# A change to a kernel

A Trainium2 kernel in raw Bass. Each change is traced through the code before it is run; then its result is given, and at the end why.

## The inputs

From the reference program:

~~~python
kernel_name = 'mk_dlrm_tower_d1_rec_r8_ca6f78'
~~~

The reference program's inputs, by name, type and shape:

~~~text
r_dense_features: float32 [2048, 128]
ids: int32 [2048, 26]
tbl_0: float32 [1000, 128]
tbl_1: float32 [12500, 128]
tbl_2: float32 [1250, 128]
tbl_3: float32 [125000, 128]
tbl_4: float32 [1250, 128]
tbl_5: float32 [1250, 128]
tbl_6: float32 [1250, 128]
tbl_7: float32 [1000, 128]
tbl_8: float32 [1000, 128]
tbl_9: float32 [12500, 128]
tbl_10: float32 [1000, 128]
tbl_11: float32 [1250, 128]
tbl_12: float32 [1250, 128]
tbl_13: float32 [1250, 128]
tbl_14: float32 [1250, 128]
tbl_15: float32 [1000, 128]
tbl_16: float32 [1250, 128]
tbl_17: float32 [12500, 128]
tbl_18: float32 [12500, 128]
tbl_19: float32 [1250, 128]
tbl_20: float32 [1250, 128]
tbl_21: float32 [1250, 128]
tbl_22: float32 [1000, 128]
tbl_23: float32 [1000, 128]
tbl_24: float32 [1250, 128]
tbl_25: float32 [1250, 128]
W_top1: float32 [607, 512]
b_top1: float32 [512]
W_top2: float32 [512, 256]
b_top2: float32 [256]
W_top3: float32 [256, 1]
~~~

## The kernel

This version passes the check below.

~~~python
from contextlib import ExitStack
import concourse.bass as bass
from concourse import mybir
F32 = mybir.dt.float32
F32R = mybir.dt.float32r
I32 = mybir.dt.int32
ALU = mybir.AluOpType
ACT = mybir.ActivationFunctionType
P = 128
D = 128
QUAD = 32
J = P // QUAD
BANK = 512
BLOCK = 4
E_RING = 10
X_SLOTS = 2
HOT_RING = 4
GATHER_GROUP = 4
HOT_TABLES = [3, 7, 7, 7]
ONE_HOT_ROWS = 1000
ALONE = 0
GROUPS = [4, 4, 4, 4]
def runs(positions):
    out = []
    for i, x in enumerate(positions):
        if out and x == out[-1][1] + out[-1][2]:
            out[-1][2] += 1
        else:
            out.append([i, x, 1])
    return out
def dlrm_kernel(nc, dense, ids, id_columns, tables, w1, b1, w2, b2, w3, out):
    B = dense.shape[0]
    TILES = B // P
    F = len(tables)
    V = F + 1
    PAIRS = V * (V - 1) // 2
    N1, N2 = w2.shape
    M1, M2 = N1 // P, N2 // P
    CH = 3
    PC = PAIRS // CH
    assert PC * CH == PAIRS and PC <= P and sum(GROUPS) == TILES and B == P * TILES
    hot = [f for f in range(F) if tables[f].shape[0] == ONE_HOT_ROWS]
    KR = 125
    KC = ONE_HOT_ROWS // KR
    NH = max(HOT_TABLES)
    BLOCKS = TILES // BLOCK
    assert len(hot) >= NH and len(HOT_TABLES) == BLOCKS
    units = [(n, i) for n in range(BLOCKS) for i in range(HOT_TABLES[n])]
    units_to = [sum(HOT_TABLES[:n]) for n in range(BLOCKS + 1)]
    UNITS = len(units)
    first_unit = [units.index(next(x for x in units if x[1] == i)) for i in range(NH)]
    members = []
    for t in range(TILES):
        arrive = [0] + [f + 1 for f in range(F) if f not in hot[:HOT_TABLES[t // BLOCK]]]
        members.append([arrive[g:g + GATHER_GROUP] for g in range(0, len(arrive), GATHER_GROUP)])
    group_at = [sum(len(m) for m in members[:t]) for t in range(TILES)]
    ring_rows = [0] * E_RING
    gathers_by = []
    for k, m in enumerate(m for tile in members for m in tile):
        ring_rows[k % E_RING] += len(m) - (0 in m)
        gathers_by.append(ring_rows[k % E_RING])
    XW = P * V
    PAD = QUAD - V
    first_pair = [g * (V - 1) - g * (g - 1) // 2 for g in range(V)]
    g_first = [sum(GROUPS[:g]) for g in range(len(GROUPS))]
    g_last = [g_first[g] + GROUPS[g] - 1 for g in range(len(GROUPS))]
    group_of = [g for g, w in enumerate(GROUPS) for _ in range(w)]
    STEPS = UNITS * KC
    def steps_before(t):
        n, k = divmod(t, BLOCK)
        here, then = units_to[min(n + 1, BLOCKS)] * KC, units_to[min(n + 2, BLOCKS)] * KC
        return here + (then - here) * k // BLOCK
    BURSTS = 4
    FILLS = [range(r, min(r + J, V - 1)) for r in range(0, V - 1, J)]
    rows_of = lambda g: [("rows", g, r) for r in FILLS]
    pairs_of = lambda g: [("pairs", g, c) for c in range(CH)]
    layer1_of = lambda g: [("layer1", g, m) for m in range(M1)]
    layer2_of = lambda g: [("layer2", g, m) for m in range(M2)]
    layer3_of = lambda g: [("layer3", g, 0)]
    after = {(t, i): [] for t in range(TILES) for i in range(BURSTS)}
    before = {t: [] for t in range(TILES + 1)}
    for g, e in enumerate(g_last):
        left = TILES - 1 - e
        if left >= 4:
            after[e + 1, 0] += rows_of(g)[:4]
            after[e + 1, 1] += rows_of(g)[4:]
            after[e + 1, 2] += pairs_of(g)[:1]
            after[e + 1, 3] += pairs_of(g)[1:]
            if left > 4:
                places = [(e + 2, 0), (e + 2, 2), (e + 3, 0), (e + 3, 2), (e + 4, 0), (e + 4, 2), (e + 5, 3)]
            else:
                places = [(e + 2, 0), (e + 2, 1), (e + 2, 2), (e + 2, 3), (e + 3, 1), (e + 3, 2), (e + 3, 3)]
            for place, part in zip(places, layer1_of(g) + layer2_of(g) + layer3_of(g)):
                after[place].append(part)
        else:
            before[e + 1] += rows_of(g) + pairs_of(g) + layer1_of(g) + layer2_of(g) + layer3_of(g)
    def mixed(picks, others):
        out = []
        for n, piece in enumerate(others):
            out += picks[len(picks) * n // len(others):len(picks) * (n + 1) // len(others)] + [piece]
        return out if others else list(picks)
    def steps_after(t, i):
        s0, s1 = steps_before(t), steps_before(t + 1)
        return min(s1, s0 - (-(s1 - s0) // BURSTS) * (i + 1))
    def between(t, i):
        picks = [("pick", t, s) for s in range(steps_after(t, i - 1), steps_after(t, i))]
        turns = [("turn", t + 1, g) for g in range(2 * i, 2 * i + 2)
                 if t + 1 < TILES - ALONE and g < len(members[t + 1])]
        return mixed(picks, turns + after[t, i])
    def at_first():
        out = []
        for s in range(steps_before(0)):
            out.append(("pick", 0, s))
            out += [("turn", 0, g) for g in range(len(members[0]))
                    if s + 1 == steps_before(0) * (4 * len(members[0]) + 6 * (g + 1)) // (10 * len(members[0]))]
        return out
    def at_start_of(t):
        return before[t] + [("turn", t, g) for g in range(len(members[t]) if TILES - ALONE <= t < TILES else 0)]
    use_at = {}
    for t in range(TILES + 1):
        for piece in before[t] + [x for i in range(BURSTS) for x in after.get((t, i), [])]:
            use_at[piece] = len(use_at)
    ctx = ExitStack()
    with ctx:
        def sb(name, shape, dt=F32):
            return ctx.enter_context(nc.sbuf_tensor(name, shape, dt))
        def sem(name):
            return ctx.enter_context(nc.semaphore(name))
        ident = sb("ident", [P, P])
        ids_sb = sb("ids_sb", [P, TILES * F], I32)
        row_of_i = sb("row_of_i", [P, KC], I32)
        row_of = sb("row_of", [P, KC])
        rows_in = sb("rows_in", [P, E_RING, GATHER_GROUP, D])
        vecs = sb("vecs", [P, X_SLOTS, XW + PAD])
        tab_hi = sb("tab_hi", [P, NH, KC, D], F32R)
        tab_lo = sb("tab_lo", [P, NH, KC, D], F32R)
        id_rows = sb("id_rows", [P, 2, BANK], I32)
        hots = sb("hots", [P, HOT_RING, BANK], F32R)
        picked = sb("picked", [P, 2, NH, BANK])
        gram = sb("gram", [P, V - 1, BLOCK, QUAD])
        pairs_row = sb("pairs_row", [P, J, PAIRS])
        pairs_col = sb("pairs_col", [P, CH, BLOCK, J, QUAD])
        dense_col = sb("dense_col", [P, 2, BLOCK, P])
        w1_dense = sb("w1_dense", [P, 2, N1])
        w1_pairs = sb("w1_pairs", [P, CH, N1])
        w2_sb = sb("w2_sb", [P, M1, N2])
        w3_sb = sb("w3_sb", [P, M2])
        b1_sb = sb("b1_sb", [P, M1])
        b2_sb = sb("b2_sb", [P, M2])
        h1 = sb("h1", [P, M1, BANK])
        h2 = sb("h2", [P, M2, BANK])
        y_sb = sb("y_sb", [P, TILES])
        stage = [h1[:, 2 * s:2 * s + 2, :].rearrange("p a n -> p (a n)")[0:KR, 0:KC * D] for s in range(2)]
        turn_ps = ctx.enter_context(nc.psum_tensor("turn_ps", [P, BANK], F32))
        gram_ps = [ctx.enter_context(nc.psum_tensor(f"gram_ps{i}", [P, BANK], F32)) for i in range(2)]
        mlp_ps = [ctx.enter_context(nc.psum_tensor(f"mlp_ps{i}", [P, BANK], F32)) for i in range(2)]
        pick_ps = [ctx.enter_context(nc.psum_tensor(f"pick_ps{i}", [P, BANK], F32)) for i in range(2)]
        ids_ps = ctx.enter_context(nc.psum_tensor("ids_ps", [P, BANK], F32))
        ids_landed = sem("ids_landed")
        landed = [sem(f"landed{s}") for s in range(E_RING)]
        dense_landed = [sem(f"dense_landed{s}") for s in range(2)]
        table_landed = [sem(f"table_landed{s}") for s in range(2)]
        id_rows_landed = [sem(f"id_rows_landed{s}") for s in range(2)]
        weights_landed = sem("weights_landed")
        ident_ready = sem("ident_ready")
        row_of_made = sem("row_of_made")
        row_of_ready = sem("row_of_ready")
        pads_zero = sem("pads_zero")
        w1_added = sem("w1_added")
        table_hi = sem("table_hi")
        table_lo = sem("table_lo")
        turned = sem("turned")
        turn_taken = sem("turn_taken")
        vecs_ready = sem("vecs_ready")
        ids_shown = sem("ids_shown")
        hot_made = sem("hot_made")
        hot_used = sem("hot_used")
        pick_taken = sem("pick_taken")
        gram_done = sem("gram_done")
        gram_taken = sem("gram_taken")
        bank_full = [sem(f"bank_full{i}") for i in range(2)]
        bank_taken = [sem(f"bank_taken{i}") for i in range(2)]
        y_stored = sem("y_stored")
        WEIGHT_LOADS = 2 + CH + 4
        block = ctx.enter_context(nc.Block())
        def wait_taken(eng, number):
            eng.wait_ge(bank_taken[number % 2], number // 2 + 1)
        def slot_vecs(t):
            return vecs[:, t % X_SLOTS, 0:XW].rearrange("p (s v) -> p s v", v=V)
        def unit_ids(u):
            n, i = units[u]
            return id_columns[hot[i]:hot[i] + 1, n * BANK:(n + 1) * BANK].to_broadcast([P, BANK])
        def units_shown(t):
            return min(UNITS, -(-min(STEPS, steps_before(t + 1) + HOT_RING) // KC))
        @block.sync
        def _(sp):
            sp.dma_start(ids_sb[:, :], ids.rearrange("(p t) f -> p (t f)", t=TILES)).then_inc(ids_landed, 16)
            def load_dense(t):
                k = group_at[t]
                if k >= E_RING:
                    sp.wait_ge(turned, k - E_RING + 1)
                sp.dma_start(rows_in[:, k % E_RING, 0, :],
                             dense.rearrange("(p t) d -> t p d", t=TILES)[t]).then_inc(dense_landed[t % 2], 16)
            def load_ids(u):
                if u >= 2:
                    sp.wait_ge(ids_shown, u - 1)
                sp.dma_start(id_rows[:, u % 2, :], unit_ids(u)).then_inc(id_rows_landed[u % 2], 16)
            def load_table(i):
                if i >= 2:
                    sp.wait_ge(table_lo, i - 1)
                sp.dma_start(stage[i % 2], tables[hot[i]].rearrange("(p c) d -> p (c d)", c=KC)
                             ).then_inc(table_landed[i % 2], 16)
            def load_unit(u):
                for i in range(NH):
                    if first_unit[i] == u + 1:
                        load_table(i)
                load_ids(u)
            load_table(0)
            load_unit(0)
            load_unit(1)
            load_dense(0)
            load_dense(1)
            sp.dma_start(w1_dense[:, 0, :], w1[0:D, :]).then_inc(weights_landed, 16)
            sp.dma_start(w1_dense[:, 1, :], w1[D + PAIRS:2 * D + PAIRS, :]).then_inc(weights_landed, 16)
            for c in range(CH):
                sp.dma_start(w1_pairs[0:PC, c, :], w1[D + c * PC:D + (c + 1) * PC, :]).then_inc(weights_landed, 16)
            sp.dma_start(w2_sb[:, :, :], w2.rearrange("(k p) n -> p k n", p=P)).then_inc(weights_landed, 16)
            sp.dma_start(w3_sb[:, :], w3.rearrange("(k p) n -> p (k n)", p=P),
                         allow_slow_non_contiguous=True).then_inc(weights_landed, 16)
            sp.dma_start(b1_sb[:, :], b1.rearrange("(k p) -> p k", p=P),
                         allow_slow_non_contiguous=True).then_inc(weights_landed, 16)
            sp.dma_start(b2_sb[:, :], b2.rearrange("(k p) -> p k", p=P),
                         allow_slow_non_contiguous=True).then_inc(weights_landed, 16)
            for u in range(2, units_to[1]):
                load_unit(u)
            u = units_to[1]
            for t in range(TILES):
                while u < units_shown(t):
                    load_unit(u)
                    u += 1
                if t + 2 < TILES:
                    load_dense(t + 2)
            wait_taken(sp, use_at["layer3", len(GROUPS) - 1, 0])
            sp.dma_start(out.rearrange("(p t) n -> p (t n)", t=TILES), y_sb[:, :]).then_inc(y_stored, 16)
            sp.wait_ge(y_stored, 16)
        @block.gpsimd
        def _(pool):
            nc.gpsimd.memset(ident[:, :], 0.0).then_inc(row_of_made, 1)
            pool.wait_ge(row_of_made, 1)
            nc.gpsimd.affine_select(out=ident[:, :], in_=ident[:, :], compare_op=ALU.not_equal, fill=1.0, base=0,
                                    pattern=[[-1, P]], channel_multiplier=1).then_inc(ident_ready, 1)
            nc.gpsimd.iota(row_of_i[:, :], [[1, KC]], base=0, channel_multiplier=KC).then_inc(row_of_made, 1)
            pool.wait_ge(ids_landed, 16)
            for t in range(TILES):
                for g, group in enumerate(members[t]):
                    k = group_at[t] + g
                    if k >= E_RING:
                        pool.wait_ge(turned, k - E_RING + 1)
                    for i, pos in enumerate(group):
                        if pos == 0:
                            continue
                        f = pos - 1
                        nc.gpsimd.indirect_dma_start(
                            rows_in[:, k % E_RING, i, :], None, tables[f],
                            bass.IndirectOffsetOnAxis(ap=ids_sb[:, t * F + f:t * F + f + 1], axis=0),
                        ).then_inc(landed[k % E_RING], 16)
        @block.tensor
        def _(pe):
            def take_bank(number):
                if number >= 2:
                    wait_taken(pe, number - 2)
                return number % 2
            def turn(t, g):
                k = group_at[t] + g
                pe.wait_ge(landed[k % E_RING], 16 * gathers_by[k])
                if g == 0:
                    pe.wait_ge(dense_landed[t % 2], 16 * (t // 2 + 1))
                if k >= 1:
                    pe.wait_ge(turn_taken, k)
                for i in range(len(members[t][g])):
                    mm = nc.tensor.transpose(turn_ps[:, i * P:(i + 1) * P],
                                             rows_in[:, k % E_RING, i, :], ident[:, :])
                mm.then_inc(turned, 1)
            def pick(s):
                u, c = divmod(s, KC)
                i = units[u][1]
                if u == first_unit[i] and c == 0:
                    pe.wait_ge(table_lo, i + 1)
                    pe.wait_ge(table_hi, i + 1)
                if c == 0 and u >= 2:
                    pe.wait_ge(pick_taken, u - 1)
                pe.wait_ge(hot_made, s + 1)
                nc.tensor.matmul(pick_ps[u % 2][:, :], tab_hi[0:KR, i, c, :], hots[0:KR, s % HOT_RING, :],
                                 start=(c == 0), stop=False)
                nc.tensor.matmul(pick_ps[u % 2][:, :], tab_lo[0:KR, i, c, :], hots[0:KR, s % HOT_RING, :],
                                 start=False, stop=(c == KC - 1)).then_inc(hot_used, 1)
            def products(t, i):
                flat = vecs[:, t % X_SLOTS, :]
                h, q0 = divmod(i * QUAD // BURSTS, QUAD // 2)
                if i == 0:
                    pe.wait_ge(vecs_ready, t + 1)
                if t >= 1 and q0 == 0:
                    pe.wait_ge(gram_taken, 2 * (t - 1) + h + 1)
                for q in range(q0, q0 + QUAD // BURSTS):
                    for j in range(J):
                        s = QUAD * j + QUAD // 2 * h + q
                        mm = nc.tensor.matmul(gram_ps[h][QUAD * j:QUAD * (j + 1), q * V:(q + 1) * V],
                                              flat[:, s * V:s * V + QUAD], flat[:, s * V:(s + 1) * V],
                                              start=True, stop=True)
                if q == QUAD // 2 - 1:
                    mm.then_inc(gram_done, 1)
            def rows(g, fill):
                w = GROUPS[g] * QUAD
                if fill[0] == 0:
                    pe.wait_ge(gram_taken, 2 * (g_last[g] + 1))
                b = take_bank(use_at["rows", g, fill])
                for i, f in enumerate(fill):
                    mm = nc.tensor.transpose(mlp_ps[b][0:w, i * P:(i + 1) * P],
                                             gram[:, f, 0:GROUPS[g], :].rearrange("p k q -> p (k q)"), ident[:, :])
                mm.then_inc(bank_full[b], 1)
            def pairs(g, c):
                w = GROUPS[g] * QUAD
                if c == 0:
                    wait_taken(pe, use_at["rows", g, FILLS[-1]])
                b = take_bank(use_at["pairs", g, c])
                for j in range(J):
                    mm = nc.tensor.transpose(mlp_ps[b][0:PC, j * w:(j + 1) * w],
                                             pairs_row[0:w, j, c * PC:(c + 1) * PC], ident[0:w, 0:w])
                mm.then_inc(bank_full[b], 1)
            def layer1(g, m):
                n = GROUPS[g] * P
                if g == 0 and m == 0:
                    pe.wait_ge(w1_added, 1)
                    pe.wait_ge(weights_landed, 16 * WEIGHT_LOADS)
                if m == 0:
                    pe.wait_ge(vecs_ready, g_last[g] + 1)
                    wait_taken(pe, use_at["pairs", g, CH - 1])
                b = take_bank(use_at["layer1", g, m])
                nc.tensor.matmul(mlp_ps[b][:, 0:n], w1_dense[:, 0, m * P:(m + 1) * P],
                                 dense_col[:, g % 2, 0:GROUPS[g], :].rearrange("p k s -> p (k s)"),
                                 start=True, stop=False)
                for c in range(CH):
                    mm = nc.tensor.matmul(
                        mlp_ps[b][:, 0:n], w1_pairs[0:PC, c, m * P:(m + 1) * P],
                        pairs_col[0:PC, c, 0:GROUPS[g], :, :].rearrange("p k j q -> p (k j q)"),
                        start=False, stop=(c == CH - 1))
                mm.then_inc(bank_full[b], 1)
            def layer2(g, m):
                n = GROUPS[g] * P
                b = take_bank(use_at["layer2", g, m])
                for k in range(M1):
                    wait_taken(pe, use_at["layer1", g, k])
                    mm = nc.tensor.matmul(mlp_ps[b][:, 0:n], w2_sb[:, k, m * P:(m + 1) * P], h1[:, k, 0:n],
                                          start=(k == 0), stop=(k == M1 - 1))
                mm.then_inc(bank_full[b], 1)
            def layer3(g, _):
                b = take_bank(use_at["layer3", g, 0])
                for m in range(M2):
                    wait_taken(pe, use_at["layer2", g, m])
                for k in range(GROUPS[g]):
                    for m in range(M2):
                        mm = nc.tensor.matmul(mlp_ps[b][:, k:k + 1], h2[:, m, k * P:(k + 1) * P], w3_sb[:, m:m + 1],
                                              start=(m == 0), stop=(m == M2 - 1))
                mm.then_inc(bank_full[b], 1)
            share = {"pick": lambda t, s: pick(s), "turn": turn, "rows": rows, "pairs": pairs, "layer1": layer1,
                     "layer2": layer2, "layer3": layer3}
            pe.wait_ge(ident_ready, 1)
            pe.wait_ge(pads_zero, X_SLOTS)
            for name, x, y in at_first():
                share[name](x, y)
            for t in range(TILES):
                for name, x, y in at_start_of(t):
                    share[name](x, y)
                for i in range(BURSTS):
                    products(t, i)
                    for name, x, y in between(t, i):
                        share[name](x, y)
            for name, x, y in at_start_of(TILES):
                share[name](x, y)
        @block.vector
        def _(dve):
            def bank_ready(number):
                dve.wait_ge(bank_full[number % 2], number // 2 + 1)
                return number % 2
            def low_half(i):
                dve.wait_ge(table_landed[i % 2], 16 * (i // 2 + 1))
                dve.wait_ge(table_hi, i + 1)
                nc.vector.tensor_tensor(tab_lo[0:KR, i, :, :].rearrange("p c d -> p (c d)"), stage[i % 2],
                                        tab_hi[0:KR, i, :, :].rearrange("p c d -> p (c d)"),
                                        ALU.subtract).then_inc(table_lo, 1)
            def hot(s):
                u, c = divmod(s, KC)
                if c == 0:
                    for i in range(NH):
                        if first_unit[i] == u + 1:
                            low_half(i)
                    dve.wait_ge(ids_shown, u + 1)
                if s >= HOT_RING:
                    dve.wait_ge(hot_used, s - HOT_RING + 1)
                nc.vector.tensor_scalar(hots[0:KR, s % HOT_RING, :], ids_ps[0:KR, :], row_of[0:KR, c:c + 1], None,
                                        ALU.is_equal).then_inc(hot_made, 1)
            def take_products(t, h):
                g = group_of[t]
                k = t - g_first[g]
                dve.wait_ge(gram_done, 2 * t + h + 1)
                nc.vector.tensor_copy(
                    gram[:, :, k, QUAD // 2 * h:QUAD // 2 * (h + 1)].rearrange("p g q -> p q g"),
                    gram_ps[h][:, 0:QUAD // 2 * V].rearrange("p (q g) -> p q g", g=V)[:, :, 0:V - 1],
                ).then_inc(gram_taken, 1)
            def rows(g, fill):
                w = GROUPS[g] * QUAD
                b = bank_ready(use_at["rows", g, fill])
                for i, f in enumerate(fill):
                    src = mlp_ps[b][0:w, i * P:(i + 1) * P].rearrange("p (j v) -> p j v", j=J)
                    op = nc.vector.tensor_copy(
                        pairs_row[0:w, :, first_pair[f]:first_pair[f] + V - 1 - f], src[:, :, f + 1:V])
                op.then_inc(bank_taken[b], 1)
            def pairs(g, c):
                w = GROUPS[g]
                b = bank_ready(use_at["pairs", g, c])
                nc.vector.tensor_copy(
                    pairs_col[0:PC, c, 0:w, :, :].rearrange("p k j q -> p j k q"),
                    mlp_ps[b][0:PC, 0:J * w * QUAD].rearrange("p (j k q) -> p j k q", j=J, q=QUAD),
                ).then_inc(bank_taken[b], 1)
            def pick(t, s):
                if s + HOT_RING < STEPS:
                    hot(s + HOT_RING)
            share = {"pick": pick, "rows": rows, "pairs": pairs}
            def do_share(pieces):
                for name, x, y in pieces:
                    if name in share:
                        share[name](x, y)
            for s in range(X_SLOTS):
                nc.vector.memset(vecs[:, s, XW:XW + PAD], 0.0).then_inc(pads_zero, 1)
            dve.wait_ge(row_of_made, 2)
            nc.vector.tensor_copy(row_of[:, :], row_of_i[:, :]).then_inc(row_of_ready, 1)
            dve.wait_ge(row_of_ready, 1)
            low_half(0)
            for s in range(HOT_RING):
                hot(s)
            do_share(at_first())
            dve.wait_ge(weights_landed, 16 * WEIGHT_LOADS)
            nc.vector.tensor_tensor(w1_dense[:, 0, :], w1_dense[:, 0, :], w1_dense[:, 1, :],
                                    ALU.add).then_inc(w1_added, 1)
            for t in range(TILES):
                do_share(at_start_of(t))
                for i in range(BURSTS):
                    do_share(between(t, i))
                    if (i + 1) % (BURSTS // 2) == 0:
                        take_products(t, i // (BURSTS // 2))
            do_share(at_start_of(TILES))
        @block.scalar
        def _(act):
            def high_half(i):
                act.wait_ge(table_landed[i % 2], 16 * (i // 2 + 1))
                nc.scalar.copy(tab_hi[0:KR, i, :, :].rearrange("p c d -> p (c d)"), stage[i % 2]).then_inc(table_hi, 1)
            def show_ids(u):
                for i in range(NH):
                    if first_unit[i] == u + 1:
                        high_half(i)
                act.wait_ge(id_rows_landed[u % 2], 16 * (u // 2 + 1))
                if u >= 1:
                    act.wait_ge(hot_made, KC * u)
                nc.scalar.copy(ids_ps[:, :], id_rows[:, u % 2, :]).then_inc(ids_shown, 1)
            def take_pick(u):
                n, i = units[u]
                act.wait_ge(hot_used, KC * (u + 1))
                if n >= 2:
                    act.wait_ge(vecs_ready, BLOCK * (n - 1))
                nc.scalar.copy(picked[:, n % 2, i, :], pick_ps[u % 2][:, :]).then_inc(pick_taken, 1)
            def pick(t, s):
                ahead = s + HOT_RING
                if ahead % KC == 0 and ahead < STEPS:
                    show_ids(ahead // KC)
                if s % KC == KC - 1:
                    take_pick(s // KC)
            def take_turned(t, g):
                g_of, slot = group_of[t], slot_vecs(t)
                if t >= X_SLOTS and g == 0:
                    act.wait_ge(gram_done, 2 * (t - X_SLOTS + 1))
                act.wait_ge(turned, group_at[t] + g + 1)
                if g == 0:
                    nc.scalar.copy(dense_col[:, g_of % 2, t - g_first[g_of], :], turn_ps[:, 0:P])
                for i, pos, n in runs(members[t][g]):
                    op = nc.scalar.copy(slot[:, :, pos:pos + n].rearrange("p s v -> p v s"),
                                        turn_ps[:, i * P:(i + n) * P].rearrange("p (v s) -> p v s", v=n))
                op.then_inc(turn_taken, 1)
            def place_picked(t, which):
                n, k = divmod(t, BLOCK)
                if not which:
                    return
                act.wait_ge(pick_taken, units_to[n] + which[-1] + 1)
                for i, pos, m in runs([hot[i] + 1 for i in which]):
                    i += which[0]
                    op = nc.scalar.copy(slot_vecs(t)[:, :, pos:pos + m].rearrange("p s v -> p v s"),
                                        picked[:, n % 2, i:i + m, k * P:(k + 1) * P])
                if which[-1] == HOT_TABLES[n] - 1:
                    op.then_inc(vecs_ready, 1)
            def bank_ready(number):
                act.wait_ge(bank_full[number % 2], number // 2 + 1)
                return number % 2
            def layer1(g, m):
                n = GROUPS[g] * P
                if g == 0 and m == 0:
                    act.wait_ge(table_lo, NH)
                    act.wait_ge(weights_landed, 16 * WEIGHT_LOADS)
                b = bank_ready(use_at["layer1", g, m])
                nc.scalar.activation(h1[:, m, 0:n], mlp_ps[b][:, 0:n], ACT.Relu,
                                     bias=b1_sb[:, m:m + 1]).then_inc(bank_taken[b], 1)
            def layer2(g, m):
                n = GROUPS[g] * P
                b = bank_ready(use_at["layer2", g, m])
                nc.scalar.activation(h2[:, m, 0:n], mlp_ps[b][:, 0:n], ACT.Relu,
                                     bias=b2_sb[:, m:m + 1]).then_inc(bank_taken[b], 1)
            def layer3(g, _):
                b = bank_ready(use_at["layer3", g, 0])
                nc.scalar.copy(y_sb[:, g_first[g]:g_first[g] + GROUPS[g]],
                               mlp_ps[b][:, 0:GROUPS[g]]).then_inc(bank_taken[b], 1)
            share = {"pick": pick, "turn": take_turned, "layer1": layer1, "layer2": layer2, "layer3": layer3}
            def do_share(pieces):
                for name, x, y in pieces:
                    if name in share:
                        share[name](x, y)
            high_half(0)
            show_ids(0)
            do_share(at_first())
            place_picked(0, range(HOT_TABLES[0]))
            for t in range(TILES):
                do_share(at_start_of(t))
                if TILES - ALONE <= t:
                    place_picked(t, range(HOT_TABLES[-1]))
                placed = 0
                for i in range(BURSTS):
                    do_share(between(t, i))
                    if i >= BURSTS - 2 and t + 1 < TILES - ALONE:
                        n, k = divmod(t + 1, BLOCK)
                        done = HOT_TABLES[n] if k else steps_after(t, i) // KC - units_to[n]
                        place_picked(t + 1, range(placed, done))
                        placed = done
            do_share(at_start_of(TILES))
def kernel(**inputs):
    import numpy as np
    import concourse.bacc as bacc
    from concourse.bass_utils import run_bass_kernel_spmd
    nc = bacc.Bacc("TRN2", target_bir_lowering=False, num_devices=1)
    arrays = {}
    def dram_in(name, a):
        a = np.ascontiguousarray(a)
        arrays[name] = a
        return nc.dram_tensor(name, a.shape, mybir.dt.from_np(a.dtype), kind="ExternalInput").ap()
    ids = np.asarray(inputs["ids"])
    B, F = ids.shape
    tiles = B // P
    dense = dram_in("dense", inputs["r_dense_features"])
    ids_ap = dram_in("ids", ids)
    id_columns = dram_in("id_columns", ids.reshape(P, tiles, F).transpose(2, 1, 0).reshape(F, B))
    tables = [dram_in(f"tbl_{f}", inputs[f"tbl_{f}"]) for f in range(F)]
    weights = [dram_in(n, inputs[n]) for n in ("W_top1", "b_top1", "W_top2", "b_top2", "W_top3")]
    out = nc.dram_tensor("y", (B, 1), F32, kind="ExternalOutput").ap()
    dlrm_kernel(nc, dense, ids_ap, id_columns, tables, *weights, out)
    r = run_bass_kernel_spmd(nc, [arrays], core_ids=[0])
    return r.results[0]["y"]
~~~

## The check

Each version is built for the chip and then run in the instruction-level simulator with its race detector on. The run must end, and the outputs must be finite and agree with the reference within bounds. A version can fail by a data race, a semaphore race, a deadlock, NaN or inf, wrong values, a read of memory that it has not written, or a refusal by the build. The simulator fills memory that was never written with NaN and refuses most reads of bytes that still belong to an earlier tile.

## Change 1, to the kernel above

~~~diff
--- before.py
+++ after.py
@@ -16,7 +16,7 @@
 X_SLOTS = 2
 HOT_RING = 4
 GATHER_GROUP = 4
-HOT_TABLES = [3, 7, 7, 7]
+HOT_TABLES = [4, 6, 7, 7]
 ONE_HOT_ROWS = 1000
 ALONE = 0
 GROUPS = [4, 4, 4, 4]
~~~

### Trace

1. The diff has one hunk: `HOT_TABLES` goes from `[3, 7, 7, 7]` to `[4, 6, 7, 7]`. It alters `units`, `units_to`, `first_unit`, `members`, `group_at` and `steps_before`. These in turn move the table loads through `stage`, the halves `tab_hi`/`tab_lo`, the pick steps, and the gather groups in `rows_in`. `NH` stays 7, so no buffer changes shape.

2. New tables of indices. `units_to` = [0, 4, 10, 17, 24], formerly [0, 3, 10, 17, 24]. UNITS stays 24; with `KC` = 1000/125 = 8, STEPS stays 192. `first_unit`: tables 0 to 3 at u = 0 to 3, table 4 at u = 8, table 5 at u = 9, table 6 at u = 16. Formerly table 6 was first used at u = 9. Table 6 is now prepared much later, because block 1 has only six hot tables.

3. Do the gather groups still fit? The seven W/`PC` constants imply 27 positions (PAIRS 351, PC 117). Block 0 now has 23 arrivals in 6 groups, block 1 has 21 in 6 groups, and later blocks have 20 in 5 groups. `range(2 * i, 2 * i + 2)` over four bursts offers 8 places, so every group is turned. The ring wait `pool.wait_ge(turned, k - E_RING + 1)` and `gathers_by` are derived from the same `members`. Closed. Correction of wording: no constant in the code is tied to seven here; 27 positions is what the pad and pair assertions are consistent with, and the later finding does not need it.

4. Does the opening run? `steps_before(0)` = 32. SP's `load_unit(2)` loads table 3 after `sp.wait_ge(table_lo, 2)`; `low_half(1)` is issued in `hot(0)`, so the wait is met. PE's pick of u = 2 waits for `pick_taken` 1, which ACT gives after `hot_used` 8. Turns fall at s + 1 = 16 up to 32, within the 32 steps. Closed.

5. Is the first tile of block 1 placed completely? For t = 3, steps run from 68 to 80. `steps_after(3, 2)` = 77, giving done = 77//8 - 4 = 5; at i = 3 it is 80//8 - 4 = 6. `place_picked` handles range(0, 5), then range(5, 6), and `which[-1] == HOT_TABLES[n] - 1` holds at 5, so `vecs_ready` rises once. For t = 4 to 6, done is 6 at i = 2, and the empty range at i = 3 returns. Closed.

6. `stage` aliases `h1`, so the last table's halves must be made before layer 1 overwrites it. The guard is on ACT: `if g == 0 and m == 0: act.wait_ge(table_lo, NH)`, that is, `table_lo` ≥ 7. Where does it stand? `g_last[0]` = 3, `left` = 12, so the first place is (e + 2, 0) = (5, 0).

7. Which pick steps have been passed there? `steps_before(5)` = 80 + (136 - 80)·1//4 = 94, and `steps_before(6)` = 108. Burst (5, 0) takes picks 94 to 97. In `between`, these mix with the turns and the layer1 piece; no pick past 97 precedes or accompanies it in that burst.

8. When does ACT prepare table 6? `high_half(6)` is inside `show_ids(u)` where `first_unit[i] == u + 1`, so at u = 15. `show_ids(15)` is called from `pick` when `ahead = s + HOT_RING` is 120, so s = 116. That lies in tile 6 (steps 108 to 121), after the layer1 piece of (5, 0) on the same ACT stream.

9. Can `table_lo` reach 7 otherwise? Its only increment is in `low_half`, once per table. `low_half(6)` is called in `hot(120)` and begins with `dve.wait_ge(table_hi, i + 1)`, here 7. The only increments of `table_hi` are in ACT's `high_half`, of which six have been issued by (5, 0). So ACT waits for `table_lo` 7, DVE for `table_hi` 7, and the seventh `high_half` is behind ACT's own wait. The cycle closes on every schedule. ScalarE's queue is strict FIFO according to the Trainium skill's PSUM page, so nothing behind the wait can go ahead.

10. Was it free before? With table 6 first at u = 9, `show_ids(8)` came at s = 60, well before step 94, so the same wait was met. Tables 4 and 5 now come at s = 52 and 60, also in time; only table 6 is late.

11. Does anything fail before tile 5? Unit slots, `id_rows` pairs and `pick_ps` reuse keep waits derived from the new lists, and u = 0 to 11 use tables already prepared. Nothing was found there. The forecast is a certain hang at `layer1(0, 0)` on ACT, with SP, PE and DVE stalling behind it; the aliasing of `h1` is never reached because the guard itself blocks.

Verdict before the run: it deadlocks (chance of passing: 2 in 100).

### Result

The version deadlocked.

~~~text
DeadlockException: Deadlock detected!
simulate(): machine quiescent with 40 timeline(s) still parked — deadlock:
  core 0 I-117: parked on SemWait { wait: SyncWait { sync_type: semaphore, id: 128, ant_name: Some("ids_shown"), wait_mode: sem_ge_imm, wait_value: Some(14), wait_reg: None }, receive_overhead_ns: 0 }
  core 0 I-2541: parked on SemWait { wait: SyncWait { sync_type: semaphore, id: 126, ant_name: Some("turn_taken"), wait_mode: sem_ge_imm, wait_value: Some(39), wait_reg: None }, receive_overhead_ns: 29 }
  core 0 I-5145: parked on SemWait { wait: SyncWait { sync_type: semaphore, id: 128, ant_name: Some("ids_shown"), wait_mode: sem_ge_imm, wait_value: Some(14), wait_reg: None }, receive_overhead_ns: 11 }
[cut]
~~~

## Trying a fix

Steps 8 and 9 found it. The printed lines fit ACT held in burst (5, 0): `ids_shown` 14 needs `show_ids(13)`, called at step 100, and `turn_taken` 39 needs a turn of burst (5, 1). Table 6 must be prepared earlier; PE's wait must stay at its use.

~~~diff
--- before.py
+++ after.py
@@ -49,5 +49,5 @@
     units_to = [sum(HOT_TABLES[:n]) for n in range(BLOCKS + 1)]
     UNITS = len(units)
-    first_unit = [units.index(next(x for x in units if x[1] == i)) for i in range(NH)]
+    first_unit = [min(units_to[2], units.index(next(x for x in units if x[1] == i))) for i in range(NH)]
     members = []
     for t in range(TILES):
@@ -285,5 +285,5 @@
                 u, c = divmod(s, KC)
                 i = units[u][1]
-                if u == first_unit[i] and c == 0:
+                if c == 0:
                     pe.wait_ge(table_lo, i + 1)
                     pe.wait_ge(table_hi, i + 1)
~~~

`first_unit[6]` becomes 10, so `high_half(6)` and `low_half(6)` come at step 68, ahead of `layer1(0, 0)` after step 94. SP loads table 6 in `load_unit(9)`, once `table_lo` is 5, supplied at step 52. The moved index would make PE miss its wait for table 6, so each unit now waits at `c == 0`. No buffer grows. A fault hidden after tile 5 is the remaining risk, and looks small. Chance of passing: 94 in 100.

The patched version passed the check.

The run confirms the patched version as a whole, which was not run on a chip. The patch cures the fault: table 6 is prepared before ACT's guard, and `HOT_TABLES` keeps its new split. It gives up preparing that table near its first use, and PE repeats waits already met on every later use of a table. Neither hunk was run without the other. No printed line shows ACT's own wait for `table_lo`; it follows from the code, the two printed counts and the pass of the patched version. A separate preparation index would leave `first_unit` and PE's line untouched.

## Why change 1 failed

An in-order stream must not wait for a count whose last increment depends on its own later code. The rule comes from the code's program order; the Trainium skill's PSUM page makes ScalarE's queue strict FIFO, so a chip would hang too (not run). The passing kernel was protected because block 1 used all seven tables, so every `high_half` stood ahead of the guard.

The trace in hindsight. Steps 6 to 9 decided it. Their numbers for the guard and the seventh `high_half` recount correctly, as do the unit tables of step 2.

Step 9 is false in "DVE for `table_hi` 7": DVE never reaches `hot(120)`. It parks in `hot(104)` on `ids_shown` 14, since ACT showed units 0 to 12 only. ACT's wait still cannot end. It is also false that `low_half(6)` begins with the wait for `table_hi`: its first wait is for `table_landed`.

Step 3 is false in "constants imply 27 positions": 28 also meets the pair assertion (378 = 3·126) and leaves `PAD` at 4, which no assertion checks. The step took that back itself. The trace named no second fault, and the patched version showed none.

To carry over. When a table of per-block counts changes, recompute where each last-needed item is first prepared and compare it, on the same engine's stream, with every wait that counts that preparation, directly or through another engine, such as `table_lo` reaching `NH`.
